# A change to a kernel

A Trainium2 kernel in Tile for eight cores. Each change is traced through the code before it is run; then its result is given, and at the end why.

## The inputs

From the reference program:

~~~python
kernel_name = 'mk_seq_postln_d1_jaxref_r4_233e1b'
_drawn_inputs = setup_float32
def setup_float32(seed: int=0):
    np.random.seed(seed)
    _w = jnp.asarray
    def _L0_attn_setup():
        import jax, jax.numpy as jnp
        import numpy as np
        D_MODEL = 512
        HEADS = 16
        HEAD_DIM = D_MODEL // HEADS
        key = jax.random.key(0)
        k1, k2, k3 = jax.random.split(key, 3)
        B, S = (1, 512)
        x = jax.random.normal(k1, (B, S, D_MODEL), dtype=jnp.float32)
        Wqkv_w = jax.random.normal(k2, (D_MODEL + 2 * HEAD_DIM, D_MODEL), dtype=jnp.float32) * D_MODEL ** (-0.5)
        Wqkv_b = jnp.zeros((D_MODEL + 2 * HEAD_DIM,), dtype=jnp.float32)
        out_w = jax.random.normal(k3, (D_MODEL, D_MODEL), dtype=jnp.float32) * D_MODEL ** (-0.5)
        out_b = jnp.zeros((D_MODEL,), dtype=jnp.float32)
        return {'x': x, 'Wqkv_w': Wqkv_w, 'Wqkv_b': Wqkv_b, 'out_w': out_w, 'out_b': out_b}
    _L0_attn_in = _L0_attn_setup()
    def _L0_ffn_setup():
        import jax, jax.numpy as jnp
        import numpy as np
        B, S, D, E, FF, TOPK = (4, 512, 512, 8, 128, 2)
        key = jax.random.key(0)
        k0, k1, k2, k3, k4 = jax.random.split(key, 5)
        x = jax.random.normal(k0, (B, S, D), dtype=jnp.float32)
        router_w = jax.random.normal(k1, (E, D), dtype=jnp.float32) * 0.02
        w1 = jax.random.normal(k2, (E, D, FF), dtype=jnp.float32) * 0.02
        w2 = jax.random.normal(k3, (E, FF, D), dtype=jnp.float32) * 0.02
        w3 = jax.random.normal(k4, (E, D, FF), dtype=jnp.float32) * 0.02
        return {'x': x, 'router_w': router_w, 'w1': w1, 'w2': w2, 'w3': w3}
    _L0_ffn_in = _L0_ffn_setup()
    _d = {'L0_attn_x': _L0_attn_in['x'], 'L0_attn_Wqkv_w': _L0_attn_in['Wqkv_w'], 'L0_attn_Wqkv_b': _L0_attn_in['Wqkv_b'], 'L0_attn_out_w': _L0_attn_in['out_w'], 'L0_attn_out_b': _L0_attn_in['out_b'], 'L0_ffn_router_w': _L0_ffn_in['router_w'], 'L0_ffn_w1': _L0_ffn_in['w1'], 'L0_ffn_w2': _L0_ffn_in['w2'], 'L0_ffn_w3': _L0_ffn_in['w3']}
    _x0 = _d['L0_attn_x']
    _d['L0_attn_x'] = jax.random.normal(jax.random.fold_in(jax.random.key(0), 1), (2, 2048, 512), dtype=_x0.dtype)
    del _x0
    return _d
def setup_float32(seed=0):
    import zlib
    import numpy as np
    out = dict(_drawn_inputs(seed))
    spreads = {'L0_attn_Wqkv_b': (0.0, 0.1), 'L0_attn_out_b': (0.0, 0.1)}
    factors = {'L0_ffn_router_w': 3.723, 'L0_ffn_w1': 3.29, 'L0_ffn_w2': 3.215, 'L0_ffn_w3': 3.214}
    for name, (base, spread) in spreads.items():
        noise = np.random.default_rng([zlib.crc32(name.encode()), seed]).standard_normal(out[name].shape)
        drawn = base * np.exp(spread * noise) if base else spread * noise
        out[name] = jnp.asarray(drawn.astype(out[name].dtype))
    for name, factor in factors.items():
        out[name] = (out[name] * factor).astype(out[name].dtype)
    return out
def setup_inputs():
    return {k: jnp.asarray(v).astype(jnp.bfloat16) for k, v in setup_float32(0).items()}
~~~

## The kernel

This version passes the check below.

~~~python
from collections import deque
import numpy as np
import ml_dtypes
import concourse.bass as bass
import concourse.tile as tile
from concourse import mybir
from concourse.libnrt import PhysicalAddress, get_dma_mask_from_physical, logical_to_physical_core_id
F32 = mybir.dt.float32
F16 = mybir.dt.float16
BF = mybir.dt.bfloat16
ACTF = mybir.ActivationFunctionType
OP = mybir.AluOpType
SHIFT = 50.0
SCALE = 32.0 ** -0.5
NODE_CORES = 128
NWARM = 15
WARM = 1.3
ET = mybir.EngineType
def input_shard_spec():
    return {"L0_attn_x": ("core_a", None, None)}
def _masks():
    m = np.zeros((4, 128, 32), np.float32)
    for c in range(4):
        for d in range(4):
            for p in range(32):
                for q in range(32):
                    ok = p < q or (p == q and (d == 0 or c + d >= 4))
                    m[c, 32 * d + p, q] = 1.0 if ok else 0.0
    return m.astype(ml_dtypes.bfloat16)
def kernel(tc, ins, outs):
    nc = tc.nc
    x = ins["L0_attn_x"]
    wqkv, bqkv = ins["L0_attn_Wqkv_w"], ins["L0_attn_Wqkv_b"]
    ow, ob = ins["L0_attn_out_w"], ins["L0_attn_out_b"]
    rw, w1, w2, w3 = ins["L0_ffn_router_w"], ins["L0_ffn_w1"], ins["L0_ffn_w2"], ins["L0_ffn_w3"]
    out = outs[0]
    PSUM = bass.MemoryType.PSUM
    mask_dram = nc.inline_tensor(_masks(), name="diag_masks")
    id16_dram = nc.inline_tensor(np.eye(128, dtype=np.float16), name="ident16")
    idb_dram = nc.inline_tensor(np.eye(128).astype(ml_dtypes.bfloat16), name="identb")
    iota_dram = nc.inline_tensor(np.tile(np.arange(8, dtype=np.float32), (128, 1)), name="iota8")
    with (
        tc.tile_pool(name="const", bufs=1) as cp,
        tc.tile_pool(name="work", bufs=2) as wp,
        tc.tile_pool(name="probs", bufs=8) as pp,
        tc.tile_pool(name="psS", bufs=3, space=PSUM) as psS,
        tc.tile_pool(name="psA", bufs=1, space=PSUM) as psA,
        tc.tile_pool(name="psM", bufs=1, space=PSUM) as psM,
    ):
        def const(shape, dt, name):
            return cp.tile(shape, dt, name=name)
        kvn = const([128, 256], F16, "kvn")
        kvall = const([128, 8, 256], F16, "kvall")
        recv = [const([128, 8, 512], BF, f"recv{s}") for s in range(4)]
        with tc.collective(
            replica_groups=[list(range(8))],
            shared_outs=[kvall[:]] + [r[:] for r in recv],
            sems=5,
        ) as cc:
            pid_sp = nc.sync.partition_id()
            pid_v = nc.vector.partition_id()
            c_sp = nc.sync.snap(pid_sp % 4)
            xt = const([128, 4, 512], BF, "xt")
            xv = x[0].rearrange("(j p c) d -> c p j d", p=128, c=4)
            wkvn = const([64, 512], BF, "wkvn")
            wqn = const([128, 4, 512], BF, "wqn")
            identb = const([128, 128], BF, "identb")
            ident16 = const([128, 128], F16, "ident16")
            bkv = const([128, 64], BF, "bkv")
            bq = const([128, 4], BF, "bq")
            mask = const([128, 32], BF, "mask")
            obb = const([128, 512], BF, "obb")
            own = const([128, 4, 512], BF, "own")
            rwn = const([8, 512], BF, "rwn")
            iota8 = const([128, 8], F32, "iota8")
            w1s = const([128, 8, 4, 128], BF, "w1s")
            w3s = const([128, 8, 4, 128], BF, "w3s")
            w2s = const([128, 8, 512], BF, "w2s")
            nc.scalar.dma_start(identb[:], idb_dram[:, :])
            nc.scalar.dma_start(wkvn[:], wqkv[512:576, :])
            nc.scalar.dma_start(ident16[:], id16_dram[:, :])
            nc.scalar.dma_start(bkv[:], bqkv[512:576].unsqueeze(0).broadcast_to([128, 64]))
            wq_v = wqkv[0:512, :].rearrange("(g p) d -> p g d", p=128)
            with tc.manual_schedule(engines={ET.SP}):
                for j in (0, 2):
                    nc.sync.dma_start(xt[:, j:j + 2, :], xv[bass.ds(c_sp, 1), :, j:j + 2, :].rearrange("o p j d -> (o p) j d"))
                nc.sync.dma_start(wqn[:, 0:2], wq_v[:, 0:2])
                with nc.allow_non_contiguous_dma(reason="small bias"):
                    nc.sync.dma_start(bq[:], bqkv[0:512].rearrange("(g p) -> p g", p=128))
                nc.sync.dma_start(wqn[:, 2:4], wq_v[:, 2:4])
                nc.sync.dma_start(mask[:], mask_dram[bass.ds(c_sp, 1)].rearrange("o p q -> (o p) q"))
            warm = const([128, 256], BF, "warm")
            eps = const([128, 1], F32, "eps")
            nc.gpsimd.memset(eps[:], 1e-5)
            mhalf = const([128, 1], F32, "mhalf")
            nc.gpsimd.memset(mhalf[:], -0.5)
            ones1 = const([1, 128], BF, "ones1")
            nc.gpsimd.memset(ones1[:], 1.0)
            Vx = const([128, 4, 4, 33], F16, "Vx")
            nc.gpsimd.memset(Vx[:], 1.0)
            VM = const([128, 16, 33], F16, "VM")
            Pd = {}
            for m in range(1, 4):
                for a in range(6):
                    t = const([128, 2, 2, 128], BF, f"Pd{m}_{a}")
                    nc.gpsimd.memset(t[:, :, :, 0:32 * m], 0.0)
                    Pd[m, a] = t
            def sbank(dt=F32):
                n = 512 if dt == F32 else 1024
                return psS.tile([128, 2, n], dt, name="S", tag="S")
            deferred = []
            def flush():
                while deferred:
                    deferred.pop(0)()
            def mtile(dt=F32):
                return psM.tile([128, 512 if dt == F32 else 1024], dt, name="M", tag="M")[:]
            accb = psA.tile([128, 512], F32, name="accb")
            cols = [0.0]
            def mm(o, lhsT, rhs, **kw):
                cols[0] += int(np.prod(o.shape[1:])) * lhsT.shape[0] / 128
                nc.tensor.matmul(o, lhsT=lhsT, rhs=rhs, **kw)
            def tp(o, i, ident):
                cols[0] += int(np.prod(o.shape[1:]))
                nc.tensor.transpose(o, i, ident)
            def keep_warm(n):
                for _ in range(n):
                    mm(accb[:, 264:512], lhsT=warm[:, 0:128], rhs=warm[:, 0:248], start=False, stop=True, skip_group_check=True)
            man = tc.manual_schedule(engines={ET.PE, ET.Activation, ET.DVE})
            man.__enter__()
            nc.vector.memset(warm[:], 0.25)
            own_slot = [None] + [nc.vector.snap((pid_v // 4) * 4 + (pid_v + dl) % 4) for dl in range(1, 4)]
            mm(accb[:], lhsT=warm[:, 0:128], rhs=warm[:].unsqueeze(1).broadcast_to([128, 2, 256]), start=True, stop=True, skip_group_check=True)
            keep_warm(NWARM)
            xT = const([128, 4, 512], BF, "xT")
            wkvT = const([128, 4, 64], BF, "wkvT")
            wqT = const([128, 4, 512], BF, "wqT")
            ps = mtile(BF)
            for k in range(4):
                tp(ps[:, k * 64:(k + 1) * 64], wkvn[:, k * 128:(k + 1) * 128], identb[0:64, 0:64])
            nc.vector.tensor_copy(wkvT[:].rearrange("p k e -> p (k e)"), ps[:, 0:256])
            keep_warm(4)
            def halves(dst, src, g):
                if g % 2 == 0:
                    nc.scalar.copy(dst, src)
                else:
                    nc.vector.tensor_copy(dst, src)
            for j in range(4):
                if j % 2 == 0:
                    ps = sbank(BF)
                for k in range(4):
                    tp(ps[:, j % 2, k * 128:(k + 1) * 128], xt[:, j, k * 128:(k + 1) * 128], identb[:])
                halves(xT[:, :, j * 128:(j + 1) * 128], ps[:, j % 2, 0:512].rearrange("p (k t) -> p k t", k=4), j)
                keep_warm(3 if j == 1 else 0)
            def wq_t(g, ps):
                for k in range(4):
                    tp(ps[:, k * 128:(k + 1) * 128], wqn[:, g, k * 128:(k + 1) * 128], identb[:])
                halves(wqT[:, :, g * 128:(g + 1) * 128], ps[:, 0:512].rearrange("p (k e) -> p k e", k=4), g)
            keep_warm(3)
            pskv = mtile()
            for j in range(4):
                for k in range(4):
                    mm(pskv[:, j * 64:(j + 1) * 64], lhsT=xT[:, k, j * 128:(j + 1) * 128], rhs=wkvT[:, k, :],
                       start=(k == 0), stop=(k == 3), skip_group_check=True)
            nc.vector.tensor_tensor(
                kvn[:].rearrange("p (j e) -> p j e", j=4), pskv[:, 0:256].rearrange("p (j e) -> p j e", j=4),
                bkv[:].unsqueeze(1).broadcast_to([128, 4, 64]), op=OP.add)
            cc.remote_dma_broadcast_einops(kvall[:], kvn[:], remote_sem=cc.sems[0], repeat="R p f -> S p R f")
            cc.wait_inc(cc.sems[0], 16, acquire=[kvall[:]])
            KT = const([128, 4, 512], F16, "KT")
            KM = const([128, 16, 128], F16, "KM")
            QT = const([128, 4, 512], F16, "QT")
            bqf = const([128, 4], F32, "bqf")
            nc.vector.tensor_copy(bqf[:], bq[:])
            def build_k(dl, kv):
                kvr = kv.rearrange("p (j e) -> p j e", j=4)
                kr = wp.tile([128, 4, 4, 32], F16, name="kr")
                nc.vector.tensor_copy(kr[:], kvr[:, :, 0:32].unsqueeze(2).broadcast_to([128, 4, 4, 32]))
                pst = mtile()
                for j in range(4):
                    mm(pst[:, j * 128:(j + 1) * 128], lhsT=kr[:, j].rearrange("p r e -> p (r e)"),
                       rhs=ident16[:], start=True, stop=True, skip_group_check=True)
                inst = nc.vector.tensor_copy(KT[:, dl, :], pst)
                nc.gpsimd.tensor_copy(Vx[:, dl, :, 0:32], kvr[:, :, 32:64])
                nc.gpsimd.tensor_copy(KM[:, :, 32 * dl:32 * dl + 32], KT[:, dl, :].rearrange("p (b i) -> p b i", i=32))
                return inst
            keep_warm(2)
            ps = sbank(BF)
            wq_t(0, ps[:, 0])
            wq_t(1, ps[:, 1])
            keep_warm(3)
            kt0 = build_k(0, kvn[:])
            def q_proj(g, ps2, act):
                for k in range(4):
                    mm(ps2, lhsT=wqT[:, k, g * 128:(g + 1) * 128], rhs=xT[:, k, :], start=(k == 0), stop=(k == 3))
                if act:
                    nc.scalar.activation(QT[:, g, :], ps2, ACTF.Identity, bias=bqf[:, g:g + 1])
                else:
                    nc.vector.tensor_scalar(QT[:, g, :], ps2, bqf[:, g:g + 1], None, op0=OP.add)
            ps = sbank()
            q_proj(0, ps[:, 0], True)
            q_proj(1, ps[:, 1], False)
            def late_q():
                ps = mtile(BF)
                wq_t(2, ps[:, 0:512])
                wq_t(3, ps[:, 512:1024])
                keep_warm(3)
                q_proj(2, mtile(), False)
                keep_warm(3)
                q_proj(3, mtile(), False)
            kvm = const([128, 3, 256], F16, "kvm")
            def remote_k(dl):
                def f():
                    nc.vector.tensor_copy(kvm[:, dl - 1, :].unsqueeze(1), kvall[:, bass.ds(own_slot[dl], 1), :])
                    build_k(dl, kvm[:, dl - 1, :])
                return f
            xb = const([128, 4, 512], F32, "xb")
            def early_loads():
                with tc.manual_schedule(engines={ET.SP}):
                    d = nc.sync.dma_start(own[:], ow[:, :].rearrange("(k p) e -> p k e", p=128))
                    tc.add_manual_dep(d.ins, kt0.ins.name, mybir.DependencyInfo(mybir.DependencyClass.Sync, mybir.DependencyReason.DATA), reason="after the K/V exchange starts")
                    nc.sync.dma_start(rwn[:], rw[:, :])
                    nc.sync.dma_start(obb[:], ob[0:512].unsqueeze(0).broadcast_to([128, 512]))
                    nc.sync.dma_start(iota8[:], iota_dram[:, :])
                    nc.sync.dma_start(w1s[:], w1[:, :, :].rearrange("e (p k) f -> p e k f", k=4))
                for j in range(4):
                    nc.gpsimd.tensor_tensor(xb[:, j, :], xt[:, j, :], obb[:], op=OP.add)
            def late_loads():
                with tc.manual_schedule(engines={ET.SP}):
                    for dl in range(4):
                        for m in range(4):
                            nc.sync.dma_start(
                                VM[32 * dl:32 * dl + 32].rearrange("p (j m) e -> p j m e", m=4)[:, :, m, :],
                                Vx[32 * m:32 * m + 32, dl, :, :])
                    nc.sync.dma_start(w3s[:], w3[:, :, :].rearrange("e (p k) f -> p e k f", k=4))
                    nc.sync.dma_start(w2s[:], w2[:, :, :].rearrange("e p d -> p e d"))
            owT = const([128, 4, 512], BF, "owT")
            rwT = const([128, 4, 8], BF, "rwT")
            def prep_ow(g):
                def f():
                    ps = ctile(BF)
                    for k in range(4):
                        tp(ps[:, k * 128:(k + 1) * 128], own[:, k, g * 128:(g + 1) * 128], identb[:])
                    nc.vector.tensor_copy(owT[:, g, :], ps[:, 0:512])
                return f
            def prep_rw():
                ps = ctile(BF)
                for k in range(4):
                    tp(ps[:, k * 8:(k + 1) * 8], rwn[:, bass.ds(k, 128, 4)], identb[0:8, 0:8])
                nc.vector.tensor_copy(rwT[:].rearrange("p k e -> p (k e)"), ps[:, 0:32])
            steps = []
            done = {}
            second = []
            now = [0]
            def add_bg(slot, new):
                for name, kind, deps, fn in new:
                    steps.append(((slot, name), kind, [((slot, d), g) for d, g in deps], fn, now[0]))
            def run_bg(kind):
                for st in steps:
                    name, k, deps, fn, born = st
                    if k in kind and now[0] > born and all(d in done and now[0] - done[d] >= g for d, g in deps):
                        steps.remove(st)
                        done[name] = now[0]
                        fn()
                        return True
                return False
            def ctile(dt=F32):
                return sbank(dt)[:, 0]
            rec = const([128, 4, 16], F32, "rec")
            ctx = const([128, 4, 512], F16, "ctx")
            osb = const([128, 4, 512], BF, "osb")
            out_v = out.rearrange("b (s p c) d -> b s p c d", s=4, p=128, c=4)
            def rstd(mv):
                rs = wp.tile([128, 1], F32, name="rs")
                nc.gpsimd.tensor_tensor(rs[:], mv[:, 1:2], eps[:], op=OP.add)
                rs2 = wp.tile([128, 1], F32, name="rs2")
                nc.gpsimd.tensor_tensor(rs2[:], rs[:], mhalf[:], op=OP.pow)
                return rs2
            def normalize(dst, src, stats):
                mv = wp.tile([128, 2], F32, name="mv")
                nc.vector.bn_aggr(mv[:], stats[:])
                rs2 = rstd(mv)
                nc.vector.tensor_scalar(dst, src, mv[:, 0:1], rs2[:], op0=OP.subtract, op1=OP.mult)
            def ctx_t(st, s, hh, ps):
                for g in (2 * hh, 2 * hh + 1):
                    tp(ps[:, g * 128:(g + 1) * 128], ctx[:, s, g * 128:(g + 1) * 128], ident16[:])
            def router_mm(st, ps):
                for k in range(4):
                    mm(ps[:, 0:8], lhsT=st["x1T"][:, k, :], rhs=rwT[:, k, :], start=(k == 0), stop=(k == 3))
            def router_copy(ps):
                sc = wp.tile([128, 8], F32, name="sc")
                nc.vector.tensor_copy(sc[:], ps[:, 0:8])
                return sc
            def router_top2(st, sc):
                m8 = wp.tile([128, 8], F32, name="m8")
                nc.vector.max(m8[:], sc[:])
                ix = wp.tile([128, 8], mybir.dt.uint32, name="ix")
                nc.vector.max_index(ix[:], m8[:], sc[:])
                d = wp.tile([128, 1], F32, name="d")
                nc.vector.tensor_tensor(d[:], m8[:, 1:2], m8[:, 0:1], op=OP.subtract)
                e = wp.tile([128, 1], F32, name="e")
                nc.scalar.activation(e[:], d[:], ACTF.Exp)
                ixf = wp.tile([128, 2], F32, name="ixf")
                nc.vector.tensor_copy(ixf[:], ix[:, 0:2])
                den = wp.tile([128, 1], F32, name="den")
                nc.vector.tensor_scalar(den[:], e[:], 2.0, 2.0, op0=OP.mult, op1=OP.add)
                p1 = wp.tile([128, 1], F32, name="p1")
                nc.vector.reciprocal(p1[:], den[:])
                p2 = wp.tile([128, 1], F32, name="p2")
                nc.vector.tensor_tensor(p2[:], p1[:], e[:], op=OP.mult)
                g1 = wp.tile([128, 8], F32, name="g1")
                nc.vector.tensor_scalar(g1[:], iota8[:], ixf[:, 0:1], p1[:], op0=OP.is_equal, op1=OP.mult)
                g2 = wp.tile([128, 8], F32, name="g2")
                nc.vector.tensor_scalar(g2[:], iota8[:], ixf[:, 1:2], p2[:], op0=OP.is_equal, op1=OP.mult)
                st["G"] = wp.tile([128, 8], F16, name="G")
                nc.vector.tensor_tensor(st["G"][:], g1[:], g2[:], op=OP.add)
                st["h"] = wp.tile([128, 8, 128], BF, name="h")
            def up_mm(st, ws, es, ps):
                for i, e in enumerate(es):
                    for k in range(4):
                        mm(ps[:, i * 128:(i + 1) * 128], lhsT=ws[:, e, k, :], rhs=st["x1T"][:, k, :],
                           start=(k == 0), stop=(k == 3), skip_group_check=True)
            def gate_tp(st, es, ps):
                for i, e in enumerate(es):
                    tp(ps[:, i * 128:(i + 1) * 128], st["G"][:, e:e + 1].broadcast_to([128, 128]), ident16[:])
            def silu_u(src, th_dt=F32):
                th = wp.tile([128, 512], th_dt, name="th")
                nc.scalar.activation(th[:], src, ACTF.Tanh, scale=0.5)
                u = wp.tile([128, 512], F32, name="u")
                nc.vector.scalar_tensor_tensor(u[:], th[:], 1.0, src, op0=OP.add, op1=OP.mult)
                return u
            def h_out(st, es):
                return st["h"][:, es[0]:es[-1] + 1, :].rearrange("p e t -> p (e t)")
            def down_mm(st, es, ps, hf, start):
                for e in es:
                    mm(ps, lhsT=st["h"][:, e, :], rhs=w2s[:, e, hf * 256:hf * 256 + 256], start=(start and e == es[0]), stop=True, skip_group_check=True)
            def half(hf):
                return slice(hf * 256, hf * 256 + 256)
            def post_steps(s):
                st = {}
                def s_ctx():
                    ps = ctile(F16)
                    ctx_t(st, s, 0, ps)
                    ctx_t(st, s, 1, ps)
                    st["ctxT"] = wp.tile([128, 4, 128], F16, name="ctxT")
                    nc.vector.tensor_copy(st["ctxT"][:].rearrange("p g q -> p (g q)"), ps[:, 0:512])
                def residual(ps, name, res, dst):
                    y = wp.tile([128, 512], F32, name=name)
                    nc.vector.tensor_tensor(y[:], ps, res, op=OP.add)
                    def f():
                        stats = wp.tile([128, 1, 6], F32, name="stats")
                        nc.vector.bn_stats(stats[:, 0, :], y[:])
                        normalize(dst, y[:], stats)
                    return f
                def s_oproj():
                    ps = mtile()
                    for g in range(4):
                        mm(ps, lhsT=st["ctxT"][:, g, :], rhs=owT[:, g, :], start=(g == 0), stop=(g == 3))
                    st["x1"] = wp.tile([128, 512], F16, name="x1")
                    residual(ps, "y", xb[:, s, :], st["x1"][:])()
                def s_x1t():
                    ps = ctile(F16)
                    for k in range(4):
                        tp(ps[:, k * 128:(k + 1) * 128], st["x1"][:, bass.ds(k, 128, 4)], ident16[:])
                    st["x1T"] = wp.tile([128, 4, 128], F16, name="x1T")
                    nc.vector.tensor_copy(st["x1T"][:].rearrange("p k q -> p (k q)"), ps[:, 0:512])
                def s_router():
                    ps = ctile()
                    router_mm(st, ps)
                    sc = router_copy(ps)
                    deferred.append(lambda: router_top2(st, sc))
                def s_up1(eh):
                    def f():
                        ps = mtile()
                        up_mm(st, w1s, range(4 * eh, 4 * eh + 4), ps)
                        x = wp.tile([128, 512], BF, name="xup")
                        nc.vector.tensor_copy(x[:], ps)
                        def g():
                            st["u", eh] = silu_u(x[:])
                        deferred.append(g)
                    return f
                def s_up3(eh):
                    def f():
                        ps = mtile()
                        up_mm(st, w3s, range(4 * eh, 4 * eh + 4), ps)
                        st["v", eh] = wp.tile([128, 512], BF, name="v")
                        nc.vector.tensor_tensor(st["v", eh][:], st["u", eh][:], ps, op=OP.mult)
                    return f
                def s_gate():
                    ps = mtile(F16)
                    gate_tp(st, range(8), ps)
                    for eh in range(2):
                        nc.vector.tensor_tensor(h_out(st, range(4 * eh, 4 * eh + 4)), st["v", eh][:], ps[:, eh * 512:(eh + 1) * 512], op=OP.mult)
                def s_down0():
                    st["ps"] = mtile()
                    for e in range(4):
                        mm(st["ps"], lhsT=st["h"][:, e, :], rhs=w2s[:, e, :], start=(e == 0), stop=True, skip_group_check=True)
                    second.append(s_down1)
                def s_down1():
                    for e in range(4, 8):
                        mm(st["ps"], lhsT=st["h"][:, e, :], rhs=w2s[:, e, :], start=False, stop=True, skip_group_check=True)
                    residual(st["ps"], "y2", st["x1"][:], osb[:, s, :])()
                    send(s)
                return [("ctx", "C", [], s_ctx), ("oproj", "M", [("ctx", 1)], s_oproj), ("x1t", "C", [("oproj", 2)], s_x1t),
                        ("router", "C", [("x1t", 1)], s_router), ("up1a", "M", [("x1t", 1)], s_up1(0)), ("up1b", "M", [("up1a", 1)], s_up1(1)),
                        ("up3a", "M", [("up1a", 2)], s_up3(0)), ("up3b", "M", [("up1b", 2), ("up3a", 1)], s_up3(1)),
                        ("gate", "M", [("router", 2), ("up3b", 1)], s_gate), ("down", "M", [("gate", 1)], s_down0)]
            tst = {}
            def tail_ctx0():
                ps = ctile(F16)
                ctx_t(tst, 3, 0, ps)
                tst["ctxT"] = wp.tile([128, 4, 128], F16, name="ctxT")
                nc.vector.tensor_copy(tst["ctxT"][:, 0:2].rearrange("p g q -> p (g q)"), ps[:, 0:256])
            def tail(fill):
                st = tst
                o = sbank()[:, 0]
                mm(o, lhsT=identb[:], rhs=xt[:, 3, :], start=True, stop=True, skip_group_check=True)
                mm(o, lhsT=ones1[:], rhs=obb[0:1, :], start=False, stop=True, skip_group_check=True)
                for g in range(2):
                    mm(o, lhsT=st["ctxT"][:, g, :], rhs=owT[:, g, :], start=False, stop=True, skip_group_check=True)
                pt = sbank(F16)
                ctx_t(st, 3, 1, pt[:, 0])
                nc.vector.tensor_copy(st["ctxT"][:, 2:4].rearrange("p g q -> p (g q)"), pt[:, 0, 256:512])
                keep_warm(3)
                for g in (2, 3):
                    mm(o, lhsT=st["ctxT"][:, g, :], rhs=owT[:, g, :], start=False, stop=True, skip_group_check=True)
                stats = wp.tile([128, 1, 6], F32, name="stats")
                nc.vector.bn_stats(stats[:, 0, :], o)
                st["x1"] = wp.tile([128, 512], F16, name="x1")
                normalize(st["x1"][:], o, stats)
                fill(2, 18)
                pt = sbank(F16)
                for k in range(4):
                    tp(pt[:, k // 2, (k % 2) * 128:(k % 2) * 128 + 128], st["x1"][:, bass.ds(k, 128, 4)], ident16[:])
                st["x1T"] = wp.tile([128, 4, 128], F16, name="x1T")
                nc.vector.tensor_copy(st["x1T"][:, 0:2].rearrange("p k q -> p (k q)"), pt[:, 0, 0:256])
                nc.scalar.copy(st["x1T"][:, 2:4].rearrange("p k q -> p (k q)"), pt[:, 1, 0:256])
                psr = sbank()[:, 0]
                router_mm(st, psr)
                lo, hi = range(4), range(4, 8)
                pa = sbank()
                up_mm(st, w1s, lo, pa[:, 0])
                router_top2(st, router_copy(psr))
                up_mm(st, w3s, lo, pa[:, 1])
                u = silu_u(pa[:, 0])
                pb = sbank()
                up_mm(st, w1s, hi, pb[:, 0])
                v0 = wp.tile([128, 512], BF, name="v")
                nc.vector.tensor_tensor(v0[:], u[:], pa[:, 1], op=OP.mult)
                pg = sbank(F16)
                gate_tp(st, lo, pg[:, 0])
                gate_tp(st, hi, pg[:, 1])
                u = silu_u(pb[:, 0])
                nc.vector.tensor_tensor(h_out(st, lo), v0[:], pg[:, 0, 0:512], op=OP.mult)
                up_mm(st, w3s, hi, pb[:, 1])
                v1 = wp.tile([128, 512], F32, name="v1")
                nc.vector.tensor_tensor(v1[:], u[:], pg[:, 1, 0:512], op=OP.mult)
                nc.vector.tensor_tensor(h_out(st, hi), v1[:], pb[:, 1], op=OP.mult)
                fill(9, 0)
                o = sbank()[:, 0]
                mm(o, lhsT=ident16[:], rhs=st["x1"][:], start=True, stop=True, skip_group_check=True)
                for e in range(8):
                    mm(o, lhsT=st["h"][:, e, :], rhs=w2s[:, e, :], start=False, stop=True, skip_group_check=True)
                stats = wp.tile([128, 1, 6], F32, name="stats")
                nc.vector.bn_stats(stats[:, 0, :], o)
                normalize(osb[:, 3, :], o, stats)
                send(3)
            def send(s):
                for arm in tc.SwitchCoreId([mybir.EngineType.Pool, mybir.EngineType.SP], n=NODE_CORES):
                    me = arm.logical % 8
                    dst = PhysicalAddress.from_phys(logical_to_physical_core_id(arm.logical - me), node_id=arm.node_id_4)
                    total = 0
                    for r in range(1, 8):
                        total += bin(get_dma_mask_from_physical(logical_to_physical_core_id(arm.logical - me + r), dst.phys)).count("1")
                    if me:
                        cc.remote_dma(recv[s][:, me, :], osb[:, s, :], remote_sem=cc.sems[1 + s], pid=dst.pnc, routing_id=dst.rid,
                                      dma_engine_mask=get_dma_mask_from_physical(arm.pa.phys, dst.phys))
                    else:
                        cc.wait_entry_barrier(synchronizes=[])
                        cc.wait_inc(cc.sems[1 + s], total, acquire=[recv[s][:]])
                        nc.sync.dma_start(out_v[0, s, :, 0, :], osb[:, s, :])
                        nc.sync.dma_start(out_v[0, s, :, 1:4, :], recv[s][:, 1:4, :])
                        nc.sync.dma_start(out_v[1, s, :, :, :], recv[s][:, 4:8, :])
            def width(kb):
                return 128 - 32 * kb[2] if kb[0] == "d" else 128
            def segment(s, hh, kbs, part, merge):
                gl, cur, off = [], [], 0
                for kb in kbs:
                    if off + 2 * width(kb) > 512:
                        gl.append(cur)
                        cur, off = [], 0
                    cur.append(kb)
                    off += 2 * width(kb)
                gl.append(cur)
                return [dict(s=s, hh=hh, kbs=g, first=i == 0, last=i == len(gl) - 1, part=part, merge=merge) for i, g in enumerate(gl)]
            seq = []
            for s in (3, 2, 1):
                for hh in range(2):
                    seq += segment(s, hh, [("f", j, 0) for j in range(s)], True, False)
            for s in (0, 1, 2, 3):
                for hh in range(2):
                    full = [("f", j, dl) for dl in range(1, 4) for j in range(s)]
                    if s == 3:
                        kbs = full[:8] + [("d", s, 0), ("d", s, 1), full[8], ("d", s, 2), ("d", s, 3)]
                    else:
                        kbs = full + [("d", s, m) for m in range(4)]
                    seq += segment(s, hh, kbs, False, s >= 1)
            pacc = const([128, 3, 2, 264], F32, "pacc")
            def kT_ap(kb, r):
                if kb[0] == "f":
                    return KT[32 * r:32 * r + 32, kb[2], 128 * kb[1]:128 * kb[1] + 128]
                return KM[32 * r:32 * r + 32, 4 * kb[1] + kb[2], :]
            def scores(u, warm_n=0):
                s, hh = u["s"], u["hh"]
                tiles = [sbank(), sbank()]
                for _ in range(warm_n):
                    mm(tiles[0][:, 0, 0:256], lhsT=warm[:, 0:128], rhs=warm[:], start=True, stop=True, skip_group_check=True)
                off = 0
                for kb in u["kbs"]:
                    w = width(kb)
                    for r2 in range(2):
                        for ch in range(2):
                            r = 2 * ch + r2
                            mm(tiles[ch][:, r2, off:off + 2 * w], lhsT=kT_ap(kb, r),
                                             rhs=QT[32 * r:32 * r + 32, 2 * hh:2 * hh + 2, 128 * s + 128 - w:128 * s + 128],
                                             start=True, stop=True, skip_group_check=True)
                    off += 2 * w
                return tiles
            cnt = {}
            def exps(u, tile_):
                kbs, res, off = u["kbs"], [], 0
                nf = 0
                while nf < len(kbs) and kbs[nf][0] == "f":
                    nf += 1
                if nf:
                    P = pp.tile([128, 2, nf, 2, 128], BF, name=f"P{nf}", tag="P")
                    nc.scalar.activation(P[:].rearrange("p r k g q -> p r (k g q)"), tile_[:, :, 0:256 * nf], ACTF.Exp, bias=-SHIFT, scale=SCALE)
                    res = [P[:, :, i] for i in range(nf)]
                    off = 256 * nf
                for kb in kbs[nf:]:
                    w, m = width(kb), kb[2]
                    if m == 0:
                        P = pp.tile([128, 2, 2, 128], BF, name="Pm0", tag="P")
                    else:
                        n = cnt.get(m, 0)
                        cnt[m] = n + 1
                        P = Pd[m, n % 6]
                    src = tile_[:, :, off:off + 2 * w].rearrange("p r (g q) -> p r g q", g=2)
                    nc.scalar.activation(P[:, :, :, 128 - w:128], src, ACTF.Exp, bias=-SHIFT, scale=SCALE)
                    nc.vector.tensor_tensor(P[:, :, :, 32 * m:32 * m + 32], P[:, :, :, 32 * m:32 * m + 32],
                                            mask[:].unsqueeze(1).unsqueeze(1).broadcast_to([128, 2, 2, 32]), op=OP.mult)
                    off += 2 * w
                    res.append(P[:])
                return res
            def av(u, ch, P):
                acc = accb[:, 0:264].rearrange("p (h e) -> p h e", h=8)
                for i, kb in enumerate(u["kbs"]):
                    v = Vx[:, kb[2], kb[1], :] if kb[0] == "f" else VM[:, 4 * kb[1] + kb[2], :]
                    for r2 in range(2):
                        for g in range(2):
                            h = 4 * g + 2 * ch + r2
                            mm(acc[:, h, :], lhsT=P[i][:, r2, g, :], rhs=v,
                                             start=(u["first"] and i == 0 and ch == 0 and r2 == 0 and g == 0),
                                             stop=True, skip_group_check=True)
                if not (u["last"] and ch == 1):
                    return
                s, hh = u["s"], u["hh"]
                if u["part"]:
                    nc.vector.tensor_copy(pacc[:, s - 1, hh, :], accb[:, 0:264])
                    return
                src = acc
                if u["merge"]:
                    src = wp.tile([128, 8, 33], F32, name="accs")
                    nc.vector.tensor_tensor(src[:], acc, pacc[:, s - 1, hh, :].rearrange("p (h e) -> p h e", h=8), op=OP.add)
                rc = rec[:, s, 8 * hh:8 * hh + 8]
                nc.vector.reciprocal(rc, src[:, :, 32])
                nc.vector.tensor_tensor(ctx[:, s, 256 * hh:256 * hh + 256].rearrange("p (h d) -> p h d", h=8),
                                        src[:, :, 0:32], rc.unsqueeze(2).broadcast_to([128, 8, 32]), op=OP.mult)
                if hh == 1 and s != 3:
                    add_bg(s, post_steps(s))
                if hh == 0 and s == 3:
                    add_bg(3, [("ctx", "C", [], tail_ctx0)])
            cols[0] = need = 0
            tiles = scores(seq[0])
            late_q()
            man.__exit__(None, None, None)
            man = tc.manual_schedule(engines={ET.PE, ET.Activation})
            man.__enter__()
            late = {2: remote_k(1), 3: remote_k(2), 4: remote_k(3)}
            early_loads()
            prev = None
            for n, u in enumerate(seq):
                P0 = exps(u, tiles[0])
                flush()
                P1 = exps(u, tiles[1])
                if n + 1 < len(seq):
                    short = need - cols[0]
                    tiles = scores(seq[n + 1], max(0, int(np.ceil(short / 256))))
                    need = max(need, cols[0] - 600) + WARM * sum(4 * 2 * width(kb) / 1.2 for kb in u["kbs"])
                if prev:
                    av(prev[0], 0, prev[1])
                    av(prev[0], 1, prev[2])
                if n in late:
                    late[n]()
                if n == 4:
                    late_loads()
                    add_bg(9, [(f"ow{g}", "C", [], prep_ow(g)) for g in range(4)] + [("rw", "C", [], prep_rw)])
                run_bg("M")
                if second:
                    second.pop()()
                run_bg("C")
                now[0] += 1
                prev = (u, P0, P1)
            av(prev[0], 0, prev[1])
            av(prev[0], 1, prev[2])
            def fill(k, w):
                ran = False
                for i in range(k):
                    now[0] += 9
                    flush()
                    ran |= run_bg("MC")
                    if second:
                        second.pop()()
                flush()
                if not ran:
                    keep_warm(w)
            print("left", [x[0] for x in steps])
            while len(steps) > 4 or any(x[0][0] == 3 for x in steps):
                fill(1, 0)
            tail(fill)
            assert not steps
            man.__exit__(None, None, None)
~~~

## The check

Each version is built for the chip and then run in the instruction-level simulator with its race detector on. The run must end, and the outputs must be finite and agree with the reference within bounds. A version can fail by a data race, a semaphore race, a deadlock, NaN or inf, wrong values, a read of memory that it has not written, or a refusal by the build. The simulator fills memory that was never written with NaN and refuses most reads of bytes that still belong to an earlier tile. Tile gives a tile its slot at its first write; tiles of one tag take their slots in the order in which the code first writes them, while other ready work may be reordered; a deadlock over slots is found when the kernel is built.

## Change 1, to the kernel above

~~~diff
--- before.py
+++ after.py
@@ -271,7 +271,7 @@
             out_v = out.rearrange("b (s p c) d -> b s p c d", s=4, p=128, c=4)
             def rstd(mv):
                 rs = wp.tile([128, 1], F32, name="rs")
-                nc.gpsimd.tensor_tensor(rs[:], mv[:, 1:2], eps[:], op=OP.add)
+                nc.vector.tensor_scalar(rs[:], mv[:, 1:2], 1e-5, None, op0=OP.add)
                 rs2 = wp.tile([128, 1], F32, name="rs2")
                 nc.gpsimd.tensor_tensor(rs2[:], rs[:], mhalf[:], op=OP.pow)
                 return rs2
@@ -400,7 +400,7 @@
                         mm(st["ps"], lhsT=st["h"][:, e, :], rhs=w2s[:, e, :], start=False, stop=True, skip_group_check=True)
                     residual(st["ps"], "y2", st["x1"][:], osb[:, s, :])()
                     send(s)
-                return [("ctx", "C", [], s_ctx), ("oproj", "M", [("ctx", 1)], s_oproj), ("x1t", "C", [("oproj", 2)], s_x1t),
+                return [("ctx", "C", [], s_ctx), ("oproj", "M", [("ctx", 1)], s_oproj), ("x1t", "C", [("oproj", 3)], s_x1t),
                         ("router", "C", [("x1t", 1)], s_router), ("up1a", "M", [("x1t", 1)], s_up1(0)), ("up1b", "M", [("up1a", 1)], s_up1(1)),
                         ("up3a", "M", [("up1a", 2)], s_up3(0)), ("up3b", "M", [("up1b", 2), ("up3a", 1)], s_up3(1)),
                         ("gate", "M", [("router", 2), ("up3b", 1)], s_gate), ("down", "M", [("gate", 1)], s_down0)]
~~~

### Trace

1. Hunks.
 - Hunk 1: in `rstd`, `rs` is written by VectorE from `mv[:, 1:2]` with immediate 1e-5, where GpSimd added `eps`. Tags `rs`, `mv`; SBUF only.
 - Hunk 2: the dependency gap of `x1t` on `oproj` becomes 3. No buffer is named, but the emission order of all later background steps moves, and with it tags `x1`, `x1T`, `u`, `v`, `G`, `h`.

2. Hunk 1: is the operand legal, and is `rs` ordered? `mv` and `rs` are [128,1] fp32 in SBUF, and `tensor_scalar(..., 2.0, 2.0, ...)` already uses immediates on this engine. The write of `rs` follows `bn_aggr`, which writes `mv` on the same engine; the Trainium skill's VectorE page warns that its DRAIN does not protect such a read. Both are tracked tiles outside any critical section, so the dependency gets its semaphore, and so does the GpSimd `pow` reading `rs`. `rs` keeps its name and 2 slots. Closed.

3. Hunk 2 needs the length of `seq`. The partial pass gives s=3: groups of 2 and 1 per `hh`, 4 units; s=2: 2; s=1: 2, so n=0..7. The main pass gives:
 - s=0: [d0,d1] (448), [d2,d3], 4 units, n=8..11;
 - s=1: 3 per `hh`, n=12..17;
 - s=2: 5 per `hh`, n=18..27;
 - s=3: 6 per `hh`, n=28..39.
`av` runs one trip late, so `add_bg` comes at n=12, 18 and 28, and `tail_ctx0` is added at n=34.

4. Running `run_bg` with one M and one C step per trip, gap 3:
 - s=0: ctx 13, oproj 14, x1t 17, up1a and router 18, up1b 19, up3a 20, up3b 21, gate 22, down 23.
 - s=1: ctx 19, oproj 24 (older steps stand first), x1t 27, up1a and router 28, up1b 29, up3a 30, up3b 31, gate 32, down 33.
 - s=2: ctx 29, oproj 34, x1t 37, up1a and router 38, up1b 39.
 - (3, ctx) at 35.
The ow and rw steps finish at n=9. After the loop `up3a`, `up3b`, `gate` and `down` of s=2 are left: 4. With gap 2 the same count puts s=2's gate at 39 and leaves only `down`.

5. Does the guard drain them? `while len(steps) > 4 or any(x[0][0] == 3 ...)` is false for 4 steps, none of slot 3. `tail` starts with all four pending. `fill(2, 18)` makes two trips, one `run_bg("MC")` each: up3a, then up3b. `fill(9, 0)` runs gate, then down with `s_down1`. `assert not steps` therefore holds.

6. Does x1 or x1T run out? s=2 and the tail are the only live holders of 2 slots, and s=2's `x1T` is last read by up3b inside `fill(2, 18)`, before the tail's `x1T`. Those tags close. `u` closes too: up3a and up3b consume s=2's pair before the tail's `silu_u`.

7. Does `v` run out? `s_up3` writes two `v` tiles for s=2, filling both `wp` slots. Their only reader is `s_gate`, now inside `fill(9, 0)`. Before that the tail writes `v0 = wp.tile(..., name="v")`, the third. Its write must wait for s=2's gate multiply. VectorE is outside the second `manual_schedule`, so that multiply could be moved ahead if it were ready. PE is no obstacle: the tail's `up_mm` and `gate_tp` before it need no `v0`, and `pg` takes psr's released bank.

8. Is the gate multiply ready? It is the first write of s=2's `h`: `nc.vector.tensor_tensor(h_out(st, ...), st["v", eh][:], ps...)`. The `tile()` call in `router_top2` takes no slot. The tail's first `h` write, `h_out(st, lo), v0[:], pg[...]`, stands earlier in the code than `fill(9, 0)`. Within tag `h` first writes keep code order, so s=2's `h` follows the tail's. Thus:
 - tail `v0` waits for a `v` slot, freed by s=2's gate multiply;
 - that multiply waits its turn in tag `h`, behind the tail's `h_out(lo)`;
 - `h_out(lo)` reads tail `v0`.
The circle closes. A free `h` slot does not open it, because the order is what blocks. With gap 2, s=2's gate stood at n=39, ahead of all this.

9. Forecast: hunk 1 is harmless. Hunk 2 delays s=2's gate past the tail's `v0` and first `h` write, giving a slot cycle through tags `v` and `h` on any schedule. It should be met when the kernel is built, as a deadlock, before any value exists.

Verdict before the run: it deadlocks (chance of passing: 5 in 100).

### Result

The version deadlocked.

~~~text
concourse.bass_interp.DeadlockException: Deadlock detected!
Tile v_2858 (needed by I-2859, InstTensorTensor from kernel.py::448) is waiting for a slot of tag 'v' (without tag= or offset=, a tile's tag is its name) of pool 'work' (bufs=2); all of that tag's slots are held by v_2745, v_2764.
If the tiles on a line above must be live at the same time, raise bufs= for their tag or give some of them another tag.
Core 0, ins I-2873, InstTensorTensor from kernel.py::453 deadlocked waiting for instruction I-2859, InstTensorTensor from kernel.py::448 to complete in instruction I-2873
Core 0, ins I-2891, InstTensorTensor from kernel.py::456 deadlocked waiting for instruction I-2873, InstTensorTensor from kernel.py::453 to start in instruction I-2891
Core 0, ins I-2892, InstTensorTensor from kernel.py::457 deadlocked waiting for instruction I-2891, InstTensorTensor from kernel.py::456 to complete in instruction I-2892
Core 0, ins I-2902, InstTensorTensor from kernel.py::392 deadlocked waiting for instruction I-2873, InstTensorTensor from kernel.py::453 to start in instruction I-2902
Core 0, ins I-2903, InstTensorTensor from kernel.py::392 deadlocked waiting for instruction I-2902, InstTensorTensor from kernel.py::392 to start in instruction I-2903
Core 0, ins I-2903, InstTensorTensor from kernel.py::392 deadlocked waiting for instruction I-2873, InstTensorTensor from kernel.py::453 to start in instruction I-2903
Core 0, ins I-2905, InstMatmult from kernel.py::121 deadlocked waiting for instruction I-2902, InstTensorTensor from kernel.py::392 to complete in instruction I-2905
Core 0, ins I-2906, InstMatmult from kernel.py::121 deadlocked waiting for instruction I-2902, InstTensorTensor from kernel.py::392 to complete in instruction I-2906
Core 0, ins I-2906, InstMatmult from kernel.py::121 deadlocked waiting for instruction I-2905, InstMatmult from kernel.py::121 to start in instruction I-2906
Core 0, ins I-2907, InstMatmult from kernel.py
~~~

## Trying a fix

Steps 7 and 8 found this fault: v_2745 and v_2764 hold tag 'v', I-2859 is the tail's v0, I-2873 its h_out(lo), and I-2902 the late gate multiply. The repair tried here emits that gate before tail while keeping gap 3, so the drain guard's threshold changes.

~~~diff
--- before.py
+++ after.py
@@ -625,5 +625,5 @@
                     keep_warm(w)
             print("left", [x[0] for x in steps])
-            while len(steps) > 4 or any(x[0][0] == 3 for x in steps):
+            while len(steps) > 1 or any(x[0][0] == 3 for x in steps):
                 fill(1, 0)
             tail(fill)
~~~

Four steps are left after the loop, so three calls of fill(1, 0) emit up3a, up3b and gate before tail. The two v tiles then have their reader ahead of v0, and tag h is written in slot order. Only down remains, inside fill(2, 18), where gap 2 also left it. The added trips put one M tile after another; each is read before the next is written. A hidden second fault from the moved steps is the remaining risk, and a small one. Chance of passing: 93 in 100.

The patched version passed the check.

The run confirms that emitting `up3a`, `up3b` and `gate` before `tail` ends the deadlock with both hunks in place; the patched version was not run on a chip. The patch cures the fault. Those three steps no longer stand among the tail's own lines. A separate tag for the tail's `v0` would likely open the circle too, since `v0` would no longer need a `v` slot; no run tried it.

## Why change 1 failed

The rule that decides the case is Tile's: tiles of one tag are first written in the order in which the code writes them, and a tile keeps its slot until its last reader is done. A reader that must free a slot of `v` therefore cannot stand, through tag `h`, behind the write that waits for that slot. With gap 2, s=2's gate came at n=39, before the tail, and that protected the same lines.

On a chip. The build stops while the instructions are being ordered, so no program exists and nothing reaches a chip.

The trace in hindsight. The trace's forecast was right, and step 8 decided it. One detail is false: step 2 gives `mv` as [128,1], but the code makes it `wp.tile([128, 2], F32, name="mv")` and only the operand `mv[:, 1:2]` is [128,1]; its conclusion stands. The counts of steps 3 and 4 hold on a recount. With gap 2, s=2 runs oproj at 32, x1t at 34, up1a at 35, up3b at 38 and gate at 39, leaving `down`, as step 4 said. The result settles step 7's doubt whether `v` runs out, and shows that a VectorE left out of `manual_schedule` does not let the gate multiply overtake. Step 2's hunk stays in the patched version, which passed; no run tested that hunk alone.

To carry over. When a gap in a background schedule grows, recount which steps slip past the main loop into the tail, and for each tag they share with it check that neither the write that waits for a slot nor a write that depends on it must come, by first-write order in a tag or by the fixed order of an engine, ahead of the reader that must free that slot.
